# A change to a kernel

A Trainium2 kernel in raw Bass. Each change is traced through the code before it is run; then its result is given, and at the end why.

## The inputs

From the reference program:

~~~python
kernel_name = 'mk_gnn_resnorm_d4_gnn_r64_3a9c32'
~~~

The reference program's inputs, by name, type and shape:

~~~text
x: float32 [100000, 32]
src: int32 [25000]
dst: int32 [25000]
edge_type_86: int32 [25000]
edge_weight: float32 [25000]
L1_gnn_w: float32 [4, 32, 32]
L1_gnn_fc_w: float32 [1, 64]
L1_gnn_fc_b: float32 [1]
L1_gnn_bias: float32 [32]
L2_gnn_weight: float32 [16, 32, 32]
L2_gnn_w_comp: float32 [86, 16]
L2_gnn_self_loop_weight: float32 [32, 32]
L2_gnn_A1_w: float32 [32, 32]
L2_gnn_A1_b: float32 [32]
L2_gnn_A2_w: float32 [32, 32]
L2_gnn_A2_b: float32 [32]
L2_gnn_rel_emb: float32 [86, 32]
~~~

## The kernel

This version passes the check below. Parts that the changes do not touch are left out, as marked.

~~~python
from contextlib import ExitStack, contextmanager
import concourse.bass as bass
from concourse import mybir
ALU = mybir.AluOpType
ACT = mybir.ActivationFunctionType
AX = mybir.AxisListType
F32 = mybir.dt.float32
F16 = mybir.dt.float16
BF16 = mybir.dt.bfloat16
I32 = mybir.dt.int32
P = 128
BIG = 1.0e30
# ... lines 13 to 19 left out
        ins.then_inc(self.sem, 1)
        self.n += 1
    def wait(self, behind=0):
        v = self.off
        if self.dyn:
            v = self.plus(v, self.trips * self.dyn)
        self.eng.wait_ge(self.sem, self.plus(v, self.n - behind))
    def seq(self, ins):
        self.do(ins)
        self.wait()
    @contextmanager
    def loop(self, count, per, dyn=0):
        start, dstart, outer = self.n, self.dyn, self.off
        with self.eng.Fori(0, count) as i:
            self.off = self.plus(outer, i * per if not dyn else i * self.trips * dyn + i * per)
            yield i
            assert (self.n - start, self.dyn - dstart) == (per, dyn), f"a round has {self.n - start}, {self.dyn - dstart}"
            self.off = outer
        self.n, self.dyn = start + per * count, dstart + dyn * count
    @contextmanager
    def trip_loop(self, per):
        start, outer = self.n, self.off
        with self.eng.Fori(0, self.trips) as i:
            self.off = self.plus(outer, i * per)
            yield i
            assert self.n - start == per, f"a round has {self.n - start} steps"
            self.off = outer
        self.n, self.dyn = start, self.dyn + per
def gnn_resnorm(nc, x, src, dst, etype, eweight, w1, fc_w, fc_b, bias1, w2, w_comp, w_self, A1w, A1b, A2w, A2b,
                rel_emb, out):
    N, D = x.shape
    E = src.shape[0]
    T = -(-E // P)
    EP = P * T
    LASTV = E - (P - 1) * T
    NH = w1.shape[0]
    NB = w2.shape[0]
    NR = w_comp.shape[0]
    NB_COL = 256
    NA_CH = -(-(N + 1) // (NB_COL * P))
    HB_COL = 784
    HH = HB_COL // 2
    HA_CH = -(-(N + 1) // (HB_COL * P))
    NT_ROWS = HA_CH * P * HB_COL
    CU = 4
    CW = 200
    LW = CW + 2 * CU
    TW = D + 4
    ZERO_DMAS = 12
    ZROW = P * CW
    U = 14
    ROUNDS = T // (2 * U)
    LAND = 16 * U
    RW = 48
    MAGIC = 12582912.0
    SINGLES = 13
    STEP_PUTS = 6
    K_STEPS = 10
    ALPHA = 0.1
    OOB = 2 * N
    NODE_P = 125
    NROWS = N // NODE_P
    CH = 20
    CR = NROWS // CH
    GT = 4
    NG = T // GT
    assert K_STEPS - 4 == ROUNDS - 1 and T % (2 * U) == 0 and T % GT == 0 and D == 32 and NROWS % CH == 0 and NG % 2 == 1
    ctx = ExitStack()
    with ctx:
        sb = lambda name, shape, dt=F32: ctx.enter_context(nc.sbuf_tensor(name, shape, dt))
        sem = lambda name: ctx.enter_context(nc.semaphore(name))
        nt_d = nc.dram_tensor("node_table", (NT_ROWS, 4), F32).ap()
        agg_d = nc.dram_tensor("appnp_table", (ZROW + 1, D), F32).ap()
        att_d = nc.dram_tensor("attention_table", (ZROW + 1, D), F32).ap()
        rgcn_d = nc.dram_tensor("rgcn_table", (ZROW + 1, D), F32).ap()
        full_d = nc.dram_tensor("sums_by_edge", (ZROW + 1, TW), F32).ap()
        list_d = [nc.dram_tensor("sums_by_list0", (ZROW + 1, TW), F32).ap(),
                  nc.dram_tensor("sums_by_list1", (ZROW + 1, D), F32).ap()]
        pay_d = nc.dram_tensor("payload", (ZROW + 1, 4), F32).ap()
        exp_d = nc.dram_tensor("list1_values_by_edge", (EP, D), F32).ap()
# ... lines 100 to 107 stand in the diff
        Y, S = YW[:, 0:T * D], SW[:, 0:T * D]
        RB = sb("RB", [P, T * RW])
        RC0 = 2 * U
        v3 = lambda t, w=D: t.rearrange("p (t d) -> p t d", d=w)
        XS3, XD3, Y3, S3 = v3(XS[:, :]), v3(XD[:, :]), v3(Y[:, :]), v3(S[:, :])
        SRD, SRS = RB[:, 0:CW * D], YW[:, 0:CW * D]
        SA = YW[:, 0:CW * D]
        sq_n = [RB[:, CW * D + b * RC0 * D:CW * D + (b + 1) * RC0 * D] for b in range(2)]
        XT0 = CW * D + 2 * RC0 * D
        xt4 = [RB[:, XT0 + b * 512:XT0 + (b + 1) * 512] for b in range(2)]
        assert XT0 + 2 * 512 <= T * RW
        ring = sb("ring", [P, 2, U * D])
        ridx = sb("ridx", [P, 2, U], I32)
        e_i = lambda name: sb(name, [P, T], I32)
        e_f = lambda name: sb(name, [P, T], F32)
        srci, dsti, etyi = e_i("srci"), e_i("dsti"), e_i("etyi")
        ew = e_f("ew")
        srcf, dstf = e_f("srcf"), e_f("dstf")
        rows0 = sb("rows0", [P, LW], I32)
        tmpi, moved = rows0[:, 0:T], dsti
        wide_f = lambda name: sb(name, [P, CW])
        smask, sfirst, send, ks = wide_f("a_s"), wide_f("b_s"), wide_f("a_d"), wide_f("b_d")
        a_s, b_s, a_d, b_d = (t[:, 0:T] for t in (smask, sfirst, send, ks))
        xsi, xdi = e_i("xsi"), e_i("xdi")
        act0 = e_f("act0")
        osi, odi = xsi, etyi
        c1, c2, c3, ginf = e_f("c1"), e_f("c2"), e_f("c3"), b_s
        t1w = sb("t1w", [P, CW])[:, :]
        vq = wide_f("posf")
        posf = vq[:, 0:T]
        qi, ti = sb("qi", [P, LW], I32), sb("ti", [P, LW], I32)
        dmask, dfirst, dend = e_f("dmask"), e_f("dfirst"), e_f("dend")
        t1c, t2c, t3 = wide_f("t1"), wide_f("t2"), e_f("t3")
        t1, t2 = t1c[:, 0:T], t2c[:, 0:T]
        iota_h = sb("iota_h", [P, NA_CH * P], F16)
        ident = sb("ident", [P, P])
        ident_h = sb("ident_h", [P, P], F16)
        up = sb("up", [P, P])
        low = sb("low", [P, P])
        ones = sb("ones", [P, P])
        dcar, dbak = sb("dcar", [P, P]), sb("dbak", [P, P])
        scar, sbak = sb("scar", [P, P]), sb("sbak", [P, P])
        sneg = sb("sneg", [P, P])
        zrow = sb("zrow", [P, TW])
        ROOTS = {"norm": (1.0, EPS), "first": (1.0, EPS / (1 + ALPHA) ** 2), "all": (1 + EPS * (1 + EPS) / 4, EPS ** 3 / 4)}
        eps_t = {kind: sb(f"eps_{kind}", [P, 1]) for kind in ROOTS}
        AW = NA_CH * P
        halves, at = YW[:, :].bitcast(F16), 0
        def half(n):
            nonlocal at
            at += 4 * n
            return halves[:, at - 4 * n:at].rearrange("p (j n) -> p j n", j=4)
        oha, ohb, oha2, ohb2 = half(AW), half(NB_COL), half(AW), half(NB_COL)
        junk = YW[:, at // 2:at // 2 + 10 * P + 4 * NB_COL]
        emask = YW[:, at // 2 + junk.shape[1]:at // 2 + junk.shape[1] + 4 * P]
        assert at // 2 + junk.shape[1] + 4 * P <= CW * D and at // 2 + junk.shape[1] >= 4 * HA_CH * HB_COL
        halves, at = SW[:, :].bitcast(F16), 16 * T
        ohaT, rhi, rlo = [half(AW), half(AW)], [half(NB_COL), half(NB_COL)], [half(NB_COL), half(NB_COL)]
        assert at <= 2 * CW * D
        ohas, ohbs = (oha, oha2), (ohb, ohb2)
        assert HA_CH == 1 and HB_COL % 2 == 0 and HH <= 512
        halves, at = YW[:, :].bitcast(F16), 0
        oh_lo = [half(HB_COL), half(HB_COL)]
        oh_hi, hi_far = [half(2 * P), half(2 * P)], half(2 * P)
        iota_w = halves[:, at:at + HB_COL]
        assert (at + HB_COL) // 2 <= 4 * (AW + NB_COL) + 10 * P + 4 * NB_COL
        zh = sb("zh", [P, 512], F16)
        cnt4 = sb("cnt4", [P, 4])
        rk4 = sb("rk4", [P, 4])
        kcol = sb("kcol", [P, 2, 4])
        z4w, e4w = sb("z4w", [P, CW * 4]), sb("e4w", [P, CW * 4])
        PAY = [z4w, e4w]
        Z0 = RB[:, 0:CW * TW].rearrange("p (j w) -> p j w", w=TW)
        FULL = RB[:, 0:T * TW].rearrange("p (j w) -> p j w", w=TW)
        lists = RB[:, CW * TW:CW * TW + 10 * LW].rearrange("p (k j) -> p k j", k=10)
        assert CW * TW + 10 * LW <= T * RW
        lkey, lval, lmask, lfirst, lnext, lact, lcnt = (lists[:, k, :] for k in range(7))
        lidx, lidx2, lq = (lists[:, k, :].bitcast(I32) for k in range(7, 10))
        cring = sb("cring", [P, 2, CU * TW])
        l0x, aidx = sb("l0x", [P, 2 * LW], I32), sb("aidx", [P, 2, 2 * CU], I32)
# ... lines 188 to 267 left out
        s_xs, s_ns, s_xd = sem("x_src_landed"), sem("degrees_landed"), sem("x_dst_landed")
# ... lines 269 to 278 left out
        s_dve = sem("dve_steps")
# ... lines 280 to 359 left out
        block = ctx.enter_context(nc.Block())
# ... lines 361 to 401 left out
        def gather_edges(pool, table, idx, dest, w, landed):
            for t in range(T):
                pool.indirect_dma_start(out=dest[:, t * w:(t + 1) * w], out_offset=None, in_=table,
                                        in_offset=bass.IndirectOffsetOnAxis(ap=idx[:, t:t + 1], axis=0)
                                        ).then_inc(landed, 16)
# ... lines 407 to 487 left out
            def write_table(tab, n, k=0):
                sp.wait_ge(s_tab, k + n)
                sp.sem_inc(s_tick[4], 1)
                sp.dma_start(dense(tab, D), S[:, :]).then_inc(s_tabw, 16)
            wide = lambda tab, w, n: tab[0:P * n, :].rearrange("(p j) w -> p (j w)", p=P)
            sp.wait_ge(s_full, 1)
            sp.dma_start(wide(full_d, TW, T), RB[:, 0:T * TW]).then_inc(s_fullw, 16)
            def write_list(v, n, tile, w, k=0):
                sp.wait_ge(s_ltab[v], k + 1)
                sp.sem_inc(s_tick[4], 1)
                rw = 2 * CU * w
                with sp.Fori(0, n) as i:
                    sp.dma_start(wide(list_d[v], w, CW)[:, bass.ds(i * rw, rw)],
                                 tile[:, bass.ds(i * rw, rw)]).then_inc(s_ltabw[v], 16)
            sp.wait_ge(s_trips[0], 1)
            n0 = sp.value_load(trips_i[0][0:1, 0:1], min_val=1, max_val=CW // (2 * CU))
            write_list(0, n0, RB, TW)
            sp.wait_ge(s_pay, 1)
            sp.dma_start(wide(pay_d, 4, CW), PAY[0][:, :]).then_inc(s_payw, 16)
            sp.wait_ge(s_trips[1], 1)
            n1 = sp.value_load(trips_i[1][0:1, 0:1], min_val=1, max_val=CW // (2 * CU))
            write_list(1, n1, SW, D)
            unlisted = x1_d[ZROW + 1:ZROW + 1 + EP, :].rearrange("(p t) d -> p (t d)", t=T)
            def write_unlisted(k):
                sp.wait_ge(s_xn, k + 1)
                sp.sem_inc(s_tick[4], 1)
                sp.dma_start(unlisted[:, bass.ds(k * (RC0 * D), RC0 * D)], xn).then_inc(s_xnw, 16)
            with sp.Fori(0, K_STEPS - 4) as k:
                write_unlisted(k)
                write_list(1, n1, SW, D, k + 1)
            sp.wait_ge(s_exp, 1)
            sp.dma_start(Y, dense(exp_d, D)).then_inc(s_expl, 16)
            write_unlisted(K_STEPS - 4)
            write_table(agg_d, 1)
            sp.wait_ge(s_trips[2], 1)
            nd = sp.value_load(trips_i[4][0:1, 0:1], min_val=1, max_val=CW // (2 * CU))
            for h in range(2):
                sp.wait_ge(s_pput[h], nd * (16 * CU))
                sp.sem_inc(s_tick[4], 1)
            sp.dma_start(e4w[:, :], inv_d.rearrange("(p j) w -> p (j w)", p=P)).then_inc(s_invl, 16)
            sp.wait_ge(s_x1, 1)
            sp.dma_start(dense(x1_d, D), XD[:, :]).then_inc(s_x1w, 16)
            sp.wait_ge(s_sgo, SINGLES)
            sp.dma_start(dense(att_d, D), S[:, :]).then_inc(s_gw, 16)
            sp.wait_ge(s_trips[3], 1)
            ns = sp.value_load(trips_i[3][0:1, 0:1], min_val=1, max_val=CW // (2 * CU))
            for h in range(2):
                sp.wait_ge(s_tput[h], ns * (16 * CU))
                sp.sem_inc(s_tick[4], 1)
                sp.wait_ge(s_aput[h], n0 * (16 * CU))
                sp.sem_inc(s_tick[4], 1)
            sp.dma_start(S[:, :], dense(attd_d, D)).then_inc(s_attl, 16)
            for h in range(2):
                sp.wait_ge(s_dput[h], ns * (16 * CU))
                sp.sem_inc(s_tick[4], 1)
            sp.dma_start(Y, dense(att_d, D)).then_inc(s_al, 16)
            write_table(rgcn_d, 2)
        @block.gpsimd
        def _(pool):
            pool.memset(ident[:, :], 0.0).then_inc(s_const, 1)
            pool.memset(ones[:, :], 1.0).then_inc(s_const, 1)
            pool.memset(up[:, :], 1.0).then_inc(s_const, 1)
            pool.memset(low[:, :], 1.0).then_inc(s_const, 1)
            pool.iota(iota_h[:, :], pattern=[[1, NA_CH * P]], base=0, channel_multiplier=0,
                      allow_small_or_imprecise_dtypes=True).then_inc(s_const, 1)
            pool.wait_ge(s_const, 5)
            pool.affine_select(out=ident[:, :], in_=ident[:, :], compare_op=ALU.not_equal, fill=1.0, base=0,
                               pattern=[[-1, P]], channel_multiplier=1).then_inc(s_const, 1)
            pool.affine_select(out=up[:, :], in_=up[:, :], compare_op=ALU.is_gt, fill=0.0, base=0,
                               pattern=[[1, P]], channel_multiplier=-1).then_inc(s_const, 1)
            pool.affine_select(out=low[:, :], in_=low[:, :], compare_op=ALU.is_gt, fill=0.0, base=0,
                               pattern=[[-1, P]], channel_multiplier=1).then_inc(s_const, 1)
            pool.iota(iota_w, pattern=[[1, HB_COL]], base=0, channel_multiplier=0,
                      allow_small_or_imprecise_dtypes=True).then_inc(s_const, 1)
            pool.iota(ramp_c[:, :], pattern=[[-1, LW]], base=CW, channel_multiplier=0,
                      allow_small_or_imprecise_dtypes=True).then_inc(s_const, 1)
            pool.iota(pb[:, 0:1], pattern=[[1, 1]], base=0, channel_multiplier=CW,
                      allow_small_or_imprecise_dtypes=True).then_inc(s_const, 1)
            pool.iota(pneg[:, :], pattern=[[1, 1]], base=0, channel_multiplier=-1,
                      allow_small_or_imprecise_dtypes=True).then_inc(s_const, 1)
# ... lines 568 to 576 stand in the diff
            pool.wait_ge(s_trips[0], 1)
            n0 = pool.value_load(trips_i[0][0:1, 0:1], min_val=1, max_val=CW // (2 * CU))
            pool.wait_ge(s_fullw, 16)
            list_dma(pool, 0, n0, 0, 0, TW, full_d[:, :])
            pool.wait_ge(s_payw, 16)
            pool.wait_ge(s_trips[1], 1)
            n1 = pool.value_load(trips_i[1][0:1, 0:1], min_val=1, max_val=CW // (2 * CU))
            list_dma(pool, 1, n1, 0, 0, 4, pay_d[:, :])
            pool.wait_ge(s_ltabw[0], n0 * 16)
            pool.sem_inc(s_tick[0], 1)
            def fetch_rows(n, idx, table, dest, staged_s, landed_s, k=0):
                width = 2 * CU * D
                get0, step0 = (n * (16 * CU), n * 4) if k else (0, 0)
                def take(h, at_, landed):
                    pool.wait_ge(landed_s[h], landed)
                    pool.sem_inc(s_tick[0], 1)
                    pool.tensor_copy(out=dest[:, bass.ds(at_, CU * D)], in_=ring[:, h, 0:CU * D]).then_inc(staged_s, 1)
                def issue(h, i, staged):
                    pool.tensor_copy(out=aidx[:, h, 0:CU], in_=idx[:, bass.ds(i * (2 * CU) + h * CU, CU)]
                                     ).then_inc(staged_s, 1)
                    pool.wait_ge(staged_s, staged)
                    pool.sem_inc(s_tick[0], 1)
                    for j in range(CU):
                        pool.indirect_dma_start(out=ring_row(h, j, D), out_offset=None, in_=table,
                                                in_offset=bass.IndirectOffsetOnAxis(ap=aidx[:, h, j:j + 1], axis=0)
                                                ).then_inc(landed_s[h], 16)
                plus = lambda a, b: a + b if k else b
                for h in range(2):
                    issue(h, 0, plus(step0, h + 1))
                with pool.Fori(1, n) as i:
                    for h in range(2):
                        take(h, i * width + (h * CU * D - width), plus(get0, i * (16 * CU)))
                        issue(h, i, plus(step0, i * 4 + 2 * h))
                for h in range(2):
                    take(h, n * width + (h * CU * D - width), n * (16 * CU * (k + 1)))
            def put_trips(idx, rows, w, table, staged_s, put_s, last):
                part = lambda i, h, n: slice((2 * i + h) * n, (2 * i + h + 1) * n) if isinstance(i, int) else (
                    bass.ds(i * (2 * n) + h * n, n))
                def trip(i, first=False):
                    for h in range(2):
                        if not first:
                            pool.wait_ge(put_s[h], i * (16 * CU))
                            pool.sem_inc(s_tick[0], 1)
                        pool.tensor_copy(out=aidx[:, h, 0:CU], in_=idx[:, part(i, h, CU)]).then_inc(staged_s, 1)
                        pool.tensor_copy(out=ring[:, h, 0:CU * w], in_=rows[:, part(i, h, CU * w)]).then_inc(staged_s, 1)
                        pool.wait_ge(staged_s, i * 4 + (2 * h + 2))
                        pool.sem_inc(s_tick[0], 1)
                        for j in range(CU):
                            pool.indirect_dma_start(out=table, out_offset=bass.IndirectOffsetOnAxis(
                                ap=aidx[:, h, j:j + 1], axis=0), in_=ring_row(h, j, w), in_offset=None,
                                bounds_check=last, oob_is_err=False).then_inc(put_s[h], 16)
                return trip
            def put_rest(trip, first, n, put_s):
                with pool.Fori(first, n) as i:
                    trip(i)
                for h in range(2):
                    pool.wait_ge(put_s[h], n * (16 * CU))
                    pool.sem_inc(s_tick[0], 1)
            def put_rows(n, idx, rows, w, table, staged_s, put_s, last):
                trip = put_trips(idx, rows, w, table, staged_s, put_s, last)
                trip(0, first=True)
                put_rest(trip, 1, n, put_s)
            put_dup = put_trips(drow, dupay, 4, inv_d[:, :], s_pset, s_pput, P * CW - 1)
            list_dma(pool, 1, n1, 1, 1, TW, list_d[0][:, :])
            pool.wait_ge(s_dupr, 1)
            pool.wait_ge(s_trips[2], 1)
            nd = pool.value_load(trips_i[4][0:1, 0:1], min_val=1, max_val=CW // (2 * CU))
            put_dup(0, first=True)
            for k in range(K_STEPS - 3):
                pool.wait_ge(s_ltabw[1], n1 * (16 * (k + 1)))
                pool.sem_inc(s_tick[0], 1)
                list_dma(pool, 1, n1, k + 2, k + 2, D, list_d[1][:, :])
                if k + 1 < STEP_PUTS:
                    put_dup(k + 1)
            list_dma(pool, 1, n1, K_STEPS - 1, K_STEPS - 1, D, exp_d[:, :], scatter=True)
            put_rest(put_dup, STEP_PUTS, nd, s_pput)
            pool.wait_ge(s_tab, 1)
            pool.memset(SRD, 0.0).then_inc(s_const, 1)
            pool.wait_ge(s_tabw, 16)
            fetch_rows(n0, rows0, agg_d[:, :], YW, s_fst, s_fget)
# ... lines 657 to 728 left out
        def _(dve):
# ... lines 730 to 765 left out
            st.do(V.tensor_scalar(xsi[:, :], srci[:, :], float(N - 1), None, ALU.min))
# ... lines 767 to 1287 left out
            def pay_take(v, cs):
                def take(i, h):
                    cs.seq(V.tensor_scalar(chunk4(PAY[v], i, h, 4), cring[:, h, 0:CU * 4].rearrange(
                        "p (j w) -> p j w", w=4), 0.0, None, ALU.add))
                    dve.sem_inc(tick, 1)
                return take
            def list_masks(v):
                key = PAY[v][:, :].rearrange("p (j w) -> p j w", w=4)[:, :, 2]
                st.do(V.tensor_tensor(lmask[:, 1:CW], key[:, 1:CW], key[:, 0:CW - 1], ALU.is_equal))
                st.do(V.memset(lmask[:, 0:1], 0.0))
                st.do(V.tensor_scalar(lkey[:, 0:CW], key, 0.0, None, ALU.is_lt))
                st.do(V.tensor_scalar(lfirst[:, 0:CW], key, dstf[:, 0:1], None, ALU.is_equal))
                st.do(V.tensor_reduce(tm[:, :], key, AX.X, ALU.max))
                st.wait()
                st.do(V.tensor_tensor(lmask[:, 0:CW], lmask[:, 0:CW], lkey[:, 0:CW], ALU.max))
                st.do(V.tensor_scalar(tm[:, :], tm[:, :], dstf[:, T - 1:T], None, ALU.is_equal))
                st.wait()
            def row_take(v, cs, w, z, zw, total, first, times=None):
                pay3 = lambda i, h: chunk4(PAY[v], i, h, 4)[:, :, 1]
                r = lambda h: cring[:, h, 0:CU * w].rearrange("p (j w) -> p j w", w=w)
                def take(i, h):
                    cs.seq(V.tensor_tensor(y4[:, :, :], r(h)[:, :, 0:D], pay3(i, h).unsqueeze(2).to_broadcast(
                        [P, CU, D]), ALU.mult))
                    dve.sem_inc(tick, 1)
                    if z is not None:
                        for j in range(CU):
                            cs.seq(V.scalar_tensor_tensor(
                                out=zr[:, j + 1, :], in0=zr[:, j, :],
                                scalar=lmask[:, bass.ds(i * (2 * CU) + h * CU + j, 1)], in1=y4[:, j, :],
                                op0=ALU.mult, op1=ALU.add))
                            dve.sem_inc(tick, 1)
                        cs.do(V.tensor_scalar(chunk4(z, i, h, zw)[:, :, 0:D], zr[:, 1:CU + 1, :], 0.0, None, ALU.add))
                        cs.do(V.tensor_scalar(zr[:, 0, :], zr[:, CU, :], 0.0, None, ALU.add))
                    if w == TW:
                        cs.do(V.tensor_scalar(lnext[:, bass.ds(i * (2 * CU) + h * CU, CU)], r(h)[:, :, D], 0.0, None,
                                              ALU.add))
                    t = chunk4(total, i, h, D)
                    if first:
                        cs.do(V.tensor_scalar(t, y4[:, :, :], 0.0, None, ALU.add))
                    elif times:
                        cs.do(V.scalar_tensor_tensor(out=t, in0=y4[:, :, :], scalar=times, in1=t, op0=ALU.mult,
                                                     op1=ALU.add))
                    else:
                        cs.do(V.tensor_tensor(t, t, y4[:, :, :], ALU.add))
                    cs.wait()
                    dve.sem_inc(tick, 1)
                return take
            def list_carry(v, cs, z, zw, count):
                st.seq(V.tensor_scalar(tl[:, 0:D], zr[:, 0, :], tm[:, 0:1], None, ALU.mult))
                dve.sem_inc(s_tail, 1)
                dve.wait_ge(s_carry, count)
                dve.sem_inc(tick, 1)
                pr8 = prod[:, 0:2 * CU * D].rearrange("p (j w) -> p j w", w=D)
                with cs.trip_loop(2) as i:
                    f = lfirst[:, bass.ds(i * (2 * CU), 2 * CU)].unsqueeze(2).to_broadcast([P, 2 * CU, D])
                    zz = z[:, bass.ds(i * (2 * CU * zw), 2 * CU * zw)].rearrange("p (j w) -> p j w", w=zw)[:, :, 0:D]
                    cs.seq(V.tensor_tensor(pr8, f, mid(bank[7][:, 0:D], 2 * CU), ALU.mult))
                    dve.sem_inc(tick, 1)
                    cs.seq(V.tensor_tensor(zz, zz, pr8, ALU.add))
                    dve.sem_inc(tick, 1)
            st.do(V.tensor_scalar(t1[:, :], ginf[:, :], float(ZROW), None, ALU.is_lt))
            st.do(V.tensor_scalar(t2[:, :], srcf[:, :], float(N), None, ALU.is_lt))
            st.wait()
            st.seq(V.tensor_tensor(act0[:, :], t1[:, :], t2[:, :], ALU.mult))
            cs = Steps(dve, s_lst[0], list_trips(0, act0, T))
            p0 = PAY[0][:, :].rearrange("p (j w) -> p j w", w=4)
            st.do(V.tensor_copy(p0[:, T:CW, :], mid(none4[:, :], CW - T)))
            st.do(V.memset(PAY[1][:, :], -1.0))
            st.do(V.tensor_scalar(p0[:, 0:T, 0], ginf[:, :], float(-ZROW), None, ALU.add))
            st.do(V.tensor_copy(p0[:, 0:T, 1], c1[:, :]))
            st.do(V.tensor_scalar(p0[:, 0:T, 2], dstf[:, :], 1.0, None, ALU.add))
            st.do(V.tensor_scalar(p0[:, 0:T, 3], NS3[:, :, 3], 2.0, None, ALU.is_lt))
            st.wait()
            shift_list(act0[:, :], PAY[0], none4[:, :])
            segments(dstf, dmask, dfirst, dcar, dbak, neg=dneg, n=nrow[0])
            nrow[0] += 1
            segment_ends(dmask, dcar, dend)
            st.seq(V.tensor_scalar(t2[:, :], NS3[:, :, 1], 0.0, None, ALU.is_equal))
            st.seq(V.tensor_tensor(t1w[:, 0:T], posf[:, :], t2[:, :], ALU.mult))
            def out_rows(key, flag, dest):
# ... lines 1368 to 1375 stand in the diff
            st.wait()
            positions(cs, act0, T, dmask, dfirst, tm[:, 0:1])
            st.do(V.tensor_copy(FULL[:, :, 0:D], S3))
            st.do(V.tensor_copy(FULL[:, :, D], lcnt[:, 0:T]))
            st.do(V.memset(FULL[:, :, D + 1:TW], 0.0))
            st.wait()
            dve.sem_inc(s_full, 1)
            list_masks(0)
            st.do(V.memset(lidx2, ZROW))
            st.wait()
            by4 = lambda ap: ap.rearrange("p (m c) -> p m c", c=CU)
            st.do(V.memset(l0x[:, :], ZROW))
            st.do(V.memset(rows0[:, CW:LW], ZROW))
            st.do(V.tensor_copy(lidx2[:, 0:CW], p0[:, :, 0]))
            st.do(V.tensor_copy(rows0[:, 0:CW], p0[:, :, 0]))
            st.wait()
            st.do(V.tensor_copy(l0x4[:, 0:CW // CU, 0, :], by4(lq[:, 0:CW])))
            st.do(V.tensor_scalar(lnext[:, 0:CW], p0[:, :, 3], 0.0, float(OOB), ALU.is_lt, ALU.mult))
            st.wait()
            st.do(V.tensor_tensor(l0x4[:, 0:CW // CU, 1, :], by4(p0[:, :, 0]), by4(lnext[:, 0:CW]), ALU.add))
            st.wait()
            st.do(V.memset(lnext, float(ZROW)))
            st.do(V.tensor_copy(p0[:, :, 3], lq[:, 0:CW]))
            dve.wait_ge(s_fullw, 16)
            st.do(V.memset(zr[:, :, :], 0.0))
            st.do(V.memset(RB[:, 0:CW * TW], 0.0))
            st.wait()
            list_gather(0, cs, 0, lidx2, row_take(0, cs, TW, RB[:, 0:CW * TW], TW, YW, True), 9)
            dve.sem_inc(s_actgo, 1)
            ncarry[0] += 1
            list_carry(0, cs, RB[:, 0:CW * TW], TW, ncarry[0])
            st.seq(V.tensor_scalar(t1w, lnext[:, 0:CW], float(ZROW), None, ALU.is_lt))
            positions(cs, t1w, CW, lmask, lfirst, tm[:, 0:1])
            st.do(V.tensor_copy(Z0[:, :, D], lcnt[:, 0:CW]))
            st.do(V.tensor_copy(p0[:, :, 0], lnext[:, 0:CW]))
            st.wait()
            dve.sem_inc(s_ltab[0], 1)
            dve.sem_inc(s_pay, 1)
            def fill0(i, h):
                V.tensor_scalar(cring[:, h, 0:CU * D].rearrange("p (j w) -> p j w", w=D), chunk4(YW, i, h, D), 0.0,
                                None, ALU.add)
            trips0 = cs.trips
            for k in range(2):
                st.seq(V.tensor_tensor(prod[:, 0:NH * D].rearrange("p (h o) -> p h o", h=NH),
                                       wcat[:, :].rearrange("p (h o) -> p h o", h=NH),
                                       mid(wsd[:, k * D:(k + 1) * D], NH), ALU.mult))
                st.seq(V.tensor_reduce(ua[:, k, :], prod[:, 0:NH * D].rearrange("p (h o) -> p h o", h=NH), AX.X,
                                       ALU.add))
            for k in range(2):
                for h in range(NH):
                    m = (k * NH + h) * D
                    st.do(V.tensor_scalar(udiag[:, m:m + D], ident[0:D, 0:D], ua[0:D, k, h:h + 1], None, ALU.mult))
            for j in range(GT):
                r = slice(32 * j, 32 * j + 32)
                st.do(V.tensor_scalar(bd1[r, j * NH * D:(j + 1) * NH * D].rearrange("i (o h) -> i o h", h=NH),
                                      wcat[r, :].rearrange("i (h o) -> i o h", h=NH), 1.0 / NH, None, ALU.mult))
                st.wait()
                st.do(V.tensor_reduce(bdm[r, j * D:(j + 1) * D], bd1[r, j * NH * D:(j + 1) * NH * D].rearrange(
                    "i (o h) -> i o h", h=NH), AX.X, ALU.add))
                for part, w in ((w16[r, 0:NB * D].rearrange("i (o b) -> i o b", b=NB),
                                 wf[r, :].rearrange("i (b o) -> i o b", b=NB)),
                                (w16[r, NB * D:(NB + 1) * D], aw[r, 0:D]),
                                (w16[r, (NB + 1) * D:(NB + 2) * D], aw[r, 2 * D:3 * D])):
                    st.seq(V.tensor_copy(part, w))
                    if j >= 2:
                        st.seq(V.tensor_tensor(part, w, part, ALU.subtract))
                st.do(V.tensor_copy(bdy[r, j * D:(j + 1) * D], aw[r, D:2 * D]))
            st.seq(V.tensor_copy(rel3[:, 0, :], relf[:, :]))
            for k in range(2):
                st.seq(V.tensor_tensor(relf[:, :], relf[:, :], rel3[:, k, :], ALU.subtract))
                st.seq(V.tensor_copy(rel3[:, k + 1, :], relf[:, :]))
            st.wait()
            dve.sem_inc(s_wb, 1)
            ones_t = ones[:, 0:1].to_broadcast([P, T]).unsqueeze(2)
            segment_sums(ones_t, c3[:, :].unsqueeze(2), 1, dmask, dfirst)
            spread_back(c3[:, :].unsqueeze(2), 1, dend, dstf)
            dve.sem_inc(s_sri, 1)
            cs = make_list(1, t1w, CW, pb[:, 0:1], float(CW - ZROW))
            list_gather(1, cs, 0, lq, pay_take(1, cs), 1)
            list_masks(1)
# ... lines 1456 to 1472 left out
            def first_parts(i):
# ... lines 1474 to 1477 left out
                st.seq(V.tensor_tensor(e, chunk(XS, i), over(c2), ALU.mult))
                st.seq(V.tensor_tensor(rb, rb, e, ALU.add))
            def unlisted_center(i):
# ... lines 1481 to 1483 left out
                st.seq(V.tensor_reduce(mean, chunk(XS, i), AX.X, ALU.add))
                st.seq(V.scalar_tensor_tensor(out=v3(xn), in0=bc3(mean, D), scalar=-1.0 / D, in1=chunk(XS, i),
                                              op0=ALU.mult, op1=ALU.add))
                dve.sem_inc(s_sqw, 1)
            def unlisted_scale(i):
                half, inv = roots[:, 0:RC], bank[2][:, 256:256 + RC]
                dve.wait_ge(s_sqr, i + 1)
                st.seq(V.tensor_reduce(half, v3(pairs[0][:, 0:RC * D]), AX.X, ALU.add))
# ... lines 1492 to 1565 left out
            st.seq(V.scalar_tensor_tensor(out=XS[:, :], in0=XS[:, :], scalar=1 + ALPHA, in1=Y, op0=ALU.mult, op1=ALU.add))
            dve.sem_inc(s_agu, 1)
            norm_run(XS, sq_n, none, none)
# ... lines 1569 to 1648 left out
            def parts16(i):
                hi, lo = (chunk16(i)[:, :, k, :] for k in range(2))
                st.seq(V.tensor_scalar(hi, chunk(XS, i), 0.0, None, ALU.add))
                st.seq(V.tensor_tensor(lo, chunk(XS, i), hi, ALU.subtract))
# ... lines 1653 to 1679 left out
            norm_run(XS, sq_2, add_bias(XS, Y), parts16, both=True)
            def relation_groups(i):
# ... lines 1682 to 1685 left out
                for j in range(RG):
# ... lines 1687 to 1690 left out
                    def basis_mult(c):
                        dve.wait_ge(s_msg, g * GT + (2 * c + 2 + MSG0))
                        dve.sem_inc(tick, 1)
                        st.do(V.tensor_tensor(wide_prods[c].rearrange("p (t o b) -> p t o b", t=2, b=NB),
                                              pairs[c][:, :].rearrange("p (t o b) -> p t o b", t=2, b=NB),
# ... lines 1696 to 1757 left out
            def out_dst(i):
                part = prods[:, :, :].rearrange("p a b -> p (a b)")[:, 0:RC * D].rearrange("p (t d) -> p t d", d=D)
                over = lambda t: cols2(t, i).unsqueeze(2).to_broadcast([P, RC, D])
                y, sums, xs, xd = (chunk(t, i) for t in (Y, S, XS, XD))
                st.seq(V.tensor_tensor(y, y, over(act0), ALU.mult))
                st.seq(V.tensor_tensor(xs, xs, y, ALU.add))
                norm_chunk((XS,), i, sq_area=sq_s)
# ... lines 1765 to 1793 left out
        def _(act):
# ... lines 1795 to 1883 left out
            for i in range(ROUNDS):
                half = roots[:, 0:RC]
                act.wait_ge(s_sqw, i + 1)
                A.activation(pairs[0][:, 0:RC * D], xn, ACT.Square).then_inc(s_sqr, 1)
# ... lines 1888 to 1907 left out
            norm_acts(XS, sq_n, singles)
# ... lines 1909 to 1948 left out
            norm_acts(XS, sq_2, both=True)
# ... lines 1950 to 1967 left out
            def out_src_fill(slot_, b):
                for t in range(U):
                    A.activation(oring[b][:, t * D:(t + 1) * D], XS[:, bass.ds(slot_ * (U * D) + t * D, D)], ACT.Copy,
# ... lines 1971 to 2209 left out
~~~

## The check

Each version is built for the chip and then run in the instruction-level simulator with its race detector on. The run must end, and the outputs must be finite and agree with the reference within bounds. A version can fail by a data race, a semaphore race, a deadlock, NaN or inf, wrong values, a read of memory that it has not written, or a refusal by the build. The simulator fills memory that was never written with NaN and refuses most reads of bytes that still belong to an earlier tile. The race detector takes semaphore waits and drains, with what follows from them, as order. Queue order serves between TensorE's matmuls and transposes, except in the row-tile case below; on another engine it does not order a compute instruction's write after an earlier compute instruction's read, whatever the distance. It also counts as data races, when nothing orders them, two engines on one PSUM bank and 32-partition quadrant, reads included; two matmuls from different row tiles of one tiling mode into one bank and quadrant; and two Pool instructions in which different Q7 cores both read or both write the same 16 partitions, the cores being counted from each operand's start partition. A wait on an engine's compute instruction covers its earlier compute instructions. Most reads of SBUF or PSUM bytes last written under another tensor's name are refused, padding included.

## Change 1, to the kernel above

~~~diff
--- before.py
+++ after.py
@@ -100,8 +100,9 @@
         attd_d = nc.dram_tensor("attention_by_edge", (EP, D), F32).ap()
         inv_d = nc.dram_tensor("repeated_edges_by_src", (P * CW, 4), F32).ap()
         x1_d = nc.dram_tensor("x1_by_edge", (ZROW + 1 + EP, D), F32).ap()
-        pairs = [ctx.enter_context(nc.psum_tensor(f"banks{2 * i}{2 * i + 1}", [P, 1024], F32)) for i in range(4)]
-        bank = [pairs[i // 2][:, (i % 2) * 512:(i % 2 + 1) * 512] for i in range(8)]
+        psum = ctx.enter_context(nc.psum_tensor("banks", [P, 8 * 512], F32))
+        bank = [psum[:, i * 512:(i + 1) * 512] for i in range(8)]
+        pairs = [psum[:, i * 1024:(i + 1) * 1024] for i in range(4)]
         pmask, pfirst, pend = bank[3][:, 0:256], bank[3][:, 256:512], bank[2][:, 0:256]
         XS = sb("XS", [P, T * D])
         XD, YW, SW = sb("XD", [P, T * D]), sb("YW", [P, CW * D]), sb("SW", [P, CW * D])
@@ -568,9 +569,9 @@
             pool.iota(pb[:, 1:2], pattern=[[1, 1]], base=CW, channel_multiplier=T,
                       allow_small_or_imprecise_dtypes=True).then_inc(s_const, 1)
             pool.wait_ge(s_ids, 1)
-            gather_edges(pool, x[:, :], xsi, XS, D, s_xs)
             pool.wait_ge(s_ntw, 16 * HA_CH)
             gather_edges(pool, nt_d[:, :], srci, S, 4, s_ns)
+            gather_edges(pool, x[:, :], xsi, XS, D, s_xs)
             gather_edges(pool, x[:, :], xdi, XD, D, s_xd)
             pool.wait_ge(s_ztab, 16 * 8)
             pool.wait_ge(s_expzw, 16 * ZERO_DMAS)
@@ -1368,8 +1369,8 @@
                 st.seq(V.scalar_tensor_tensor(out=t2[:, :], in0=key[:, :], scalar=float(-OOB), in1=flag[:, :],
                                               op0=ALU.add, op1=ALU.mult))
                 st.seq(V.tensor_scalar(dest[:, :], t2[:, :], float(OOB), None, ALU.add))
+            dve.wait_ge(s_xs, 16 * T)
             out_rows(srcf, t1w[:, 0:T], osi)
-            dve.wait_ge(s_xs, 16 * T)
             st.seq(V.tensor_tensor(Y3, XS3, bc3(c2[:, :], D), ALU.mult))
             segment_sums(Y3, S3, D, dmask, dfirst)
             st.do(V.memset(tm[:, :], 1.0))
~~~

### Trace

1. The hunks, in order.
 - Hunk 1 replaces four two-bank PSUM tensors `banks01` to `banks67`, each [P, 1024] F32, by one tensor `banks` of [P, 4096] F32. `bank[i]` and `pairs[i]` become slices of it.
 - Hunk 2 moves the Pool call `gather_edges(pool, x[:, :], xsi, XS, D, s_xs)` from before `wait_ge(s_ntw, ...)` to after the `srci` gather into S. It touches xsi, XS, S, srci, s_xs, s_ns.
 - Hunk 3 moves the DVE wait `dve.wait_ge(s_xs, 16 * T)` above `out_rows(srcf, t1w[:, 0:T], osi)`.

2. Does the single PSUM tensor fit? 4096 × 4 bytes is 16384 bytes per partition. The Trainium skill's PSUM page gives 8 banks of 2 KiB, so it fits exactly. The old four took 4 × 4096 = 16384 bytes as well, so no room was left for any further PSUM tensor before either.

3. Do the slices land on the right banks? `bank[0]` is columns 0:512, or bytes 0 to 2047. `bank[3]` is 1536:2048, bytes 6144 to 8191. `bank[7]` is 3584:4096, the last bank. `pairs[1]` is 1024:2048, covering banks 2 and 3, as `pairs[i // 2]` did. If the old tensors were placed in order, every address is unchanged; otherwise only the bank numbers are permuted. Either way, the eight `bank[i]` stay in distinct banks, and none of them straddles a boundary.

4. Does every printed use survive `pairs[i]` turning from a tensor into an access pattern? `pairs[0][:, 0:RC*D]`, `v3(pairs[0][:, 0:RC * D])` and `pairs[c][:, :].rearrange(...)` are slices and a rearrange, both of which `bank[i]` already accepted as a sliced pattern: `bank[7][:, 0:D]`. The partition step is now a 4096-element row in dim 0; later dims stay within their slice. Uses in left-out lines cannot be checked. Reads under another tensor's name cannot arise from this, since there is now one name.

5. Pool order after hunk 2: wait s_ids, wait s_ntw at `16 * HA_CH`, T gathers into S with s_ns reaching 16·T, T gathers into XS with s_xs reaching 16·T, then T into XD. Totals per semaphore are unchanged, so the DVE's `16 * T` is still met exactly by the T-th gather's full increment.

6. Who else touches xsi? `osi, odi = xsi, etyi`, so `out_rows(srcf, ..., osi)` overwrites the offsets of the XS gathers. In the old order those gathers were issued ahead of the S gathers. In the new order s_ns at 16·T says nothing about them, because they are issued later. Could gather T-1 still be reading `xsi[:, T-1:T]` when `st.seq(V.tensor_scalar(dest...))` writes it? The moved wait precedes `out_rows`, and all 16·T increments mean that every XS gather has landed, hence has read its offsets. That write is ordered.

7. The first write of xsi, `V.tensor_scalar(xsi[:, :], srci..., ALU.min)`, precedes the gathers through `pool.wait_ge(s_ids, 1)`, which still stands above them. The s_ids increment itself is in left-out lines; the move only takes the gathers further past it.

8. Is XS read too early? The first printed DVE reader is `Y3 = XS3 * c2`, still after the s_xs wait. XS has its own allocation `sb("XS", ...)`, not a view of YW, SW or RB. A later landing could only hurt a reader that relied on s_ns; none is printed between.

9. Can the delay close a cycle? The XS gathers now need s_ntw. For a deadlock, the node-table write must depend on s_xs. The S gathers already stood behind s_ntw, and the DVE reads their result `NS3[:, :, 3]` before the s_xs wait in its own stream. So the DVE has already passed the node-table stage by then. The Pool issues the XS gathers next without any wait in between. No cycle appears in the printed lines.

10. Does moving the wait past `out_rows` hold back anything the Pool needs? After s_ns the Pool runs through both x gathers without asking for a DVE step, so the three `out_rows` instructions are only delayed. The XD gather is last as before, on its own xdi and s_xd.

11. Weighing: no fault was found. The riskiest new access is the DVE write of osi over xsi, now after gathers issued later, and `dve.wait_ge(s_xs, 16 * T)` placed ahead of it closes that. What remains is unseen use of `pairs` as a tensor, or an unseen reliance on XS landing before s_ns. The forecast is a pass.

Verdict before the run: it passes the check (chance of passing: 83 in 100).

### Result

The version passed the check. It also gave the right result on a Trainium2 chip.

## Why change 1 passed

A near version failed with a data race:

~~~text
RaceCondition: Single-core race (core 0)
WRITE(xsi) without proper synchronization with prior op READ(xsi) that updates x_src_landed to 16, but this WRITE only waited on x_src_landed >= 0.
Prior Instruction I-937 :  PL DMACopy out=[dt.float32@XS_set:[[6272, 128], [1, 32]]] in=[dt.float32@in_x_dram_set:[[32, 100000], [1, 32]], dt.int32@xsi_set:[[196, 128], [1, 1]], R[Pool_last_index_935]] queue=qPoolDynamic mode=Copy oob_is_err=True cce_op=AluOpType.bypass single_packet=False ant_dge_precooked=False  update:S[x_src_landed]+=16
[cut]
~~~

From that version to this one:

~~~diff
--- before.py
+++ after.py
@@ -1370,6 +1370,6 @@
                                               op0=ALU.add, op1=ALU.mult))
                 st.seq(V.tensor_scalar(dest[:, :], t2[:, :], float(OOB), None, ALU.add))
+            dve.wait_ge(s_xs, 16 * T)
             out_rows(srcf, t1w[:, 0:T], osi)
-            dve.wait_ge(s_xs, 16 * T)
             st.seq(V.tensor_tensor(Y3, XS3, bc3(c2[:, :], D), ALU.mult))
             segment_sums(Y3, S3, D, dmask, dfirst)
~~~

The easiest place to break is `xsi`, which `osi, odi = xsi, etyi` reuses as the destination of `out_rows(srcf, t1w[:, 0:T], osi)`. Its old contents are the row offsets that the gathers into XS read through `idx[:, t:t + 1]`.

With the S gathers now issued before the XS gathers, degrees that have landed in S no longer come after the XS gathers in Pool's issue order. Something must show that the offsets have been consumed before DVE overwrites them. `dve.wait_ge(s_xs, 16 * T)` does so: every XS gather adds 16 on completion, so the full count means all T have landed, offsets read.

The near version differs only in having that wait one line lower, after `out_rows`. Its message names this pair: WRITE(xsi) against the READ(xsi) of I-937, the Pool DMACopy into XS that brings `x_src_landed` to 16, with the write having waited only for `x_src_landed >= 0`. The rule comes from the message and the check: a DVE write needs a wait or an explicit drain, or what follows from them, that covers the earlier read. The Trainium skill's DMA page adds that only the full completion increment shows a transfer is done.

The PSUM hunk keeps eight 512-column banks in 16 KiB.

The trace in hindsight. The forecast was right. Step 6 decided it: the alias `osi, odi = xsi, etyi`, the later issue of the XS gathers, and the moved wait that covers their offset reads; the near version's message confirms that hazard. One detail is false: step 10 counts three `out_rows` instructions, but `out_rows` issues two, a `scalar_tensor_tensor` and a `tensor_scalar`; its conclusion does not depend on that count. The other totals recount: 8 × 2048 bytes and 4 × 4096 bytes both give 16384, and T gathers of 16 give `16 * T`. Steps 4, 7 and 8 rested partly on left-out lines: unseen uses of `pairs`, the `s_ids` increment, and unprinted readers of XS. The pass settles for the checker that the sliced `pairs` builds, that no early XS read races, and that no cycle closes (step 9).

To carry over. When indirect gathers are issued later than before, check each tile that reuses their index buffer: its first overwrite must be ordered behind those gathers, as by a wait on their own full completion count; the semaphore of gathers issued ahead of them says nothing about them.
